# A change to a kernel

A Trainium2 kernel in raw Bass. Each change is traced through the code before it is run; then its result is given, and at the end why.

## The inputs

From the reference program:

~~~python
kernel_name = 'mk_early_fusion_d1_tok_img768_r4_8fd924'
~~~

The reference program's inputs, by name, type and shape:

~~~text
x: float32 [64, 96, 96, 3]
txt: float32 [64, 32, 192]
L0_tok_W: float32 [768, 192]
L0_tok_b: float32 [192]
L0_attn_Wq: float32 [192, 192]
L0_attn_Wk: float32 [192, 192]
L0_attn_Wv: float32 [192, 192]
L0_attn_Wo: float32 [192, 192]
L0_attn_proj: float32 [64, 16]
L0_ffn_in_weight: float32 [768, 192]
L0_ffn_in_bias: float32 [768]
L0_ffn_out_weight: float32 [768, 192]
~~~

## The kernel

This version passes the check below. Parts that the changes do not touch are left out, as marked.

~~~python
from contextlib import ExitStack
import numpy as np
import concourse.bass as bass
from concourse import mybir
from concourse.alu_op_type import AluOpType as ALU
F32 = mybir.dt.float32
F32R = mybir.dt.float32r
ACT = mybir.ActivationFunctionType
AX_X = mybir.AxisListType.X
P = 128
IMAGES, SIDE, CHANNELS, PATCH = 64, 96, 3, 16
GRID = SIDE // PATCH
PATCHES = GRID * GRID
TEXT = 32
SEQ = PATCHES + TEXT
DIM, HEADS = 192, 12
DH = DIM // HEADS
FEAT = 64
PATCH_DIM = PATCH * PATCH * CHANNELS
KC = PATCH_DIM // P
HID = 768
HC = HID // P
LN_EPS = 1e-5
KERNEL_EPS = 1e-4
REST = DIM - P
PAIRS = HEADS // 2
HALF = DIM // 2
VW = DH + 1
QUAD = 32
G = 4
GROUPS = IMAGES // G
GT = G * SEQ
EMB_TILES = IMAGES * PATCHES // P
SUB = 2
LOADS = 3
BODY = SUB * LOADS
ROUNDS = EMB_TILES // BODY
RING = 3
FT = 256
F_ITERS = IMAGES * SEQ // FT
TT = FT // P
def split_passes(hi0, lo0, hi1, lo1, x_hi0, x_lo0, x_st1):
    return [(hi0, x_hi0), (lo0, x_hi0), (hi0, x_lo0), (hi1, x_st1), (lo1, x_st1[0:REST])]
def since(value):
    return max(value, 0) if isinstance(value, int) else value
class Weights:
    def __init__(self, nc, ctx):
        def sb(name, shape, dt=F32):
            return ctx.enter_context(nc.sbuf_tensor(name, shape, dt))
# ... lines 50 to 61 left out
        self.w2_parts = sb("w2_parts", [P, HC, 2, DIM], F32R)
        self.b1 = sb("b1_sb", [P, HC])
class Embedding:
    def __init__(self, nc, ctx, raw, acc, x_tiles, tok_w, tok_b, patches):
        def sb(name, shape, dt=F32):
            return ctx.enter_context(nc.sbuf_tensor(name, shape, dt))
        def sem(name):
            return ctx.enter_context(nc.semaphore(name))
# ... lines 70 to 88 left out
    def sync_first(self, sp):
        def load(n):
            sp.dma_start(self.raw[n], self.x_tiles[n]).then_inc(self.loaded[n], 16)
        sp.dma_start(self.w_raw[:], self.tok_w.rearrange("(c p) n -> p c n", p=P)).then_inc(self.tok_w_in, 16)
        load(0)
        sp.dma_start(self.bias[:], self.tok_b.unsqueeze(0).to_broadcast([P, DIM])).then_inc(self.tok_b_in, 16)
        for n in range(1, LOADS):
            load(n)
    def sync_tile(self, sp, r, u, more=True):
        t = r * BODY + u
        if u % SUB == 0 and more:
            k = u // SUB
            sp.wait_ge(self.lo_done, t + SUB)
            sp.dma_start(self.raw[k], self.x_tiles[bass.ds(r * LOADS + (k + LOADS), 1)].squeeze(0)
                         ).then_inc(self.loaded[k], 16)
        sp.wait_ge(self.out_done, t + 1)
        sp.dma_start(self.patches[bass.ds(t * P, P), :], self.emb[:, u % RING]).then_inc(self.stored[u % RING], 16)
    def scalar_tile(self, act, r, u):
        t = r * BODY + u
        n, s = u // SUB, u % SUB
        if s == 0:
            act.wait_ge(self.loaded[n], 16 * (r + 1))
        act.wait_ge(self.mm_done, since(t - RING + 1))
        self.nc.scalar.activation(self.x_hi[:, u % RING], self.raw[n][:, :, s * P:(s + 1) * P],
                                  ACT.Copy).then_inc(self.hi_done, 1)
    def vector_first(self, dve):
        dve.wait_ge(self.tok_w_in, 16)
        self.nc.vector.tensor_copy(self.w_parts[:, :, 0], self.w_raw[:]).then_inc(self.w_split, 1)
        dve.wait_ge(self.w_split, 1)
        self.nc.vector.tensor_tensor(self.w_parts[:, :, 1], self.w_raw[:], self.w_parts[:, :, 0].bitcast(F32),
                                     ALU.subtract).then_inc(self.w_split, 1)
        dve.wait_ge(self.tok_b_in, 16)
    def vector_finish(self, dve, r, u):
        t, s = r * BODY + u, u % RING
        dve.wait_ge(self.mm_done, t + 1)
        dve.wait_ge(self.out_done, since(t - RING + 1))
        self.nc.vector.tensor_tensor(self.part[:, s], self.acc[s][:, DIM:2 * DIM], self.bias[:],
                                     ALU.add).then_inc(self.part_done, 1)
        dve.wait_ge(self.part_done, t + 1)
        dve.wait_ge(self.stored[s], 16 * (r * (BODY // RING) + u // RING))
        self.nc.vector.tensor_tensor(self.emb[:, s], self.acc[s][:, 0:DIM], self.part[:, s],
                                     ALU.add).then_inc(self.out_done, 1)
    def vector_tile(self, dve, r, u):
        t = r * BODY + u
        n, s = u // SUB, u % SUB
        dve.wait_ge(self.hi_done, t + 1)
        dve.wait_ge(self.mm_done, since(t - RING + 1))
        self.nc.vector.tensor_tensor(self.x_lo[:, u % RING], self.raw[n][:, :, s * P:(s + 1) * P],
                                     self.x_hi[:, u % RING].bitcast(F32), ALU.subtract).then_inc(self.lo_done, 1)
        if u > 0:
            self.vector_finish(dve, r, u - 1)
        elif not isinstance(r, int) or r > 0:
            self.vector_finish(dve, r - 1, BODY - 1)
    def tensor_tile(self, pe, r, u):
        t, s = r * BODY + u, u % RING
        pe.wait_ge(self.lo_done, t + 1)
        pe.wait_ge(self.out_done, since(t - RING + 1))
        for c in range(KC):
            self.nc.tensor.matmul(self.acc[s][:, 0:2 * DIM], self.x_hi[:, s, c],
                                  self.w_parts[:, c].rearrange("p k n -> p (k n)"),
                                  start=(c == 0), stop=False, skip_group_check=True)
            last = self.nc.tensor.matmul(self.acc[s][:, 0:DIM], self.x_lo[:, s, c], self.w_parts[:, c, 0],
                                         start=False, stop=(c == KC - 1), skip_group_check=True)
        last.then_inc(self.mm_done, 1)
    def rounds(self, eng, tile, between=lambda: None):
        for u in range(BODY):
            tile(eng, 0, u)
        between()
        with eng.Fori(1, ROUNDS - 1) as r:
            for u in range(BODY):
                tile(eng, r, u)
class FeedForward:
    def __init__(self, nc, ctx, w, e, banks, mixed, mixed_stored, out):
        def sb(name, shape, dt=F32):
            return ctx.enter_context(nc.sbuf_tensor(name, shape, dt))
        def sem(name):
            return ctx.enter_context(nc.semaphore(name))
        def cut(buffer, *sizes):
            letters = " ".join("abcd"[:len(buffer.shape) - 1])
            flat = buffer.rearrange(f"p {letters} -> p ({letters})")
            ends = np.cumsum(sizes)
            return [flat[:, int(end - size):int(end)] for size, end in zip(sizes, ends)]
        def rows(piece):
            return piece.rearrange("p (b d) -> p b d", b=TT)
# ... lines 173 to 215 left out
    def rows(self, dram, g):
        return dram[bass.ds(g * FT, FT), :].rearrange("(a p) d -> p a d", p=P)
    def pipeline(self, eng, cycle):
        def single(i):
            cycle(eng, i, i % 2, [0 <= i + d < F_ITERS for d in (-2, -1, 0, 1, 2)])
        single(2)
        with eng.Fori(3, F_ITERS - 3, 2) as i:
            cycle(eng, i, 1, [True] * 5)
            cycle(eng, i + 1, 0, [True] * 5)
        for i in range(F_ITERS - 2, F_ITERS + 2):
            single(i)
    def load(self, sp, g, par):
        if isinstance(g, int) and g < GROUPS:
            sp.wait_ge(self.mixed_stored, 16 * (g + 1))
        sp.wait_ge(self.xn_ready, since(TT * g))
        sp.dma_start(self.h_in[par][:], self.rows(self.rows_in, g)).then_inc(self.h_loaded, 16)
    def load_residual(self, sp, g):
        sp.wait_ge(self.part_ready, since(TT * g))
        sp.dma_start(self.h_res[:], self.rows(self.rows_in, g)).then_inc(self.res_loaded, 16)
    def root(self, pool, g, par):
        pool.wait_ge(self.moments, TT * (g + 1))
        pool.wait_ge(self.xn_ready, since(TT * g))
        self.nc.gpsimd.tensor_tensor(self.var_eps[:], self.bn_mv[par][:, :, 1], self.ln_eps[:],
                                     ALU.add).then_inc(self.var_ready, 1)
        pool.wait_ge(self.var_ready, g + 1)
        self.nc.gpsimd.tensor_tensor(self.rstd[:], self.var_eps[:], self.pow_tile[:], ALU.pow).then_inc(self.rstd_ready, 1)
    def transposed_hi(self, act, g, par):
        act.wait_ge(self.up_mm, since(HC * (g - 1)))
        act.wait_ge(self.x_transposed, 2 * g + 1)
        self.nc.scalar.activation(self.xt0[par][:, 0], self.tr[0][:, 0:FT], ACT.Copy).then_inc(self.xt_hi, 1)
        act.wait_ge(self.x_transposed, 2 * g + 2)
        self.nc.scalar.activation(self.xt1[par][0:REST], self.tr[1][0:REST, 0:FT], ACT.Copy).then_inc(self.xt_hi, 1)
    def take_moments(self, dve, g, par):
        dve.wait_ge(self.h_loaded, 16 * (g + 1))
        for b in range(TT):
            self.nc.vector.bn_stats(self.bn_st[:, b], self.h_in[par][:, b]).then_inc(self.stats, 1)
        dve.wait_ge(self.stats, TT * (g + 1))
        self.nc.vector.memset(self.carrier[:], 0.0)
        for b in range(TT):
            self.nc.vector.bn_aggr(self.bn_mv[par][:, b], self.bn_st[:, b]).then_inc(self.moments, 1)
    def norm(self, dve, g, par):
        dve.wait_ge(self.rstd_ready, g + 1)
        dve.wait_ge(self.x_transposed, since(2 * g))
        for b in range(TT):
            self.nc.vector.tensor_scalar(self.xn[:, b], self.h_in[par][:, b], self.bn_mv[par][:, b, 0:1],
                                         self.rstd[:, b:b + 1], ALU.subtract, ALU.mult).then_inc(self.xn_ready, 1)
    def transposed_lo(self, dve, g, par):
        dve.wait_ge(self.xt_hi, 2 * g + 1)
        self.nc.vector.tensor_tensor(self.xt0[par][:, 1], self.tr[0][:, 0:FT], self.xt0[par][:, 0].bitcast(F32),
                                ALU.subtract).then_inc(self.xt_lo, 1)
        dve.wait_ge(self.xt_hi, 2 * g + 2)
        self.nc.vector.tensor_tensor(self.xt1[par][REST:P], self.tr[1][0:REST, 0:FT], self.xt1[par][0:REST].bitcast(F32),
                                ALU.subtract).then_inc(self.xt_lo, 1)
    def residual(self, dve, g, par):
        dve.wait_ge(self.res_loaded, 16 * (g + 1))
        dve.wait_ge(self.res_ready, since(TT * g))
        dve.wait_ge(self.down_mm, HC * (g + 1))
        for b in range(TT):
            self.nc.vector.tensor_tensor(self.part[:, b], self.down[par][b][:, DIM:2 * DIM], self.h_res[:, b],
                                    ALU.add).then_inc(self.part_ready, 1)
        dve.wait_ge(self.part_ready, TT * (g + 1))
        dve.wait_ge(self.stored, since(16 * g))
        for b in range(TT):
            self.nc.vector.tensor_tensor(self.h_out[:, b], self.down[par][b][:, 0:DIM], self.part[:, b],
                                    ALU.add).then_inc(self.res_ready, 1)
    def transpose_x(self, pe, g):
        pe.wait_ge(self.xn_ready, TT * (g + 1))
        pe.wait_ge(self.xt_lo, since(2 * g))
        for cols, bank in ((slice(0, P), self.tr[0]), (slice(P, DIM), self.tr[1][0:REST])):
            for b in range(TT):
                last = self.nc.tensor.transpose(bank[:, b * P:(b + 1) * P], self.xn[:, b, cols], self.w.ident[:])
            last.then_inc(self.x_transposed, 1)
    def up_chunk(self, pe, g, par, c):
        if c == 0:
            pe.wait_ge(self.xt_lo, 2 * (g + 1))
        pe.wait_ge(self.gelu_done, since(HC * g + c - 1))
        pe.wait_ge(self.hid_hi_ready, since(HC * g + c - 1))
        s = slice(c * P, (c + 1) * P)
        ps5 = split_passes(self.w.w1a_hi[:, s], self.w.w1a_lo[:, s], self.w.w1b_hi[:, s], self.w.w1b_lo[0:REST, s],
                           self.xt0[par][:, 0], self.xt0[par][:, 1], self.xt1[par][:])
        for n, (wt, x) in enumerate(ps5):
            last = self.nc.tensor.matmul(self.up[c % 2][:, 0:FT], wt, x, start=(n == 0), stop=(n == 4))
        last.then_inc(self.up_mm, 1)
    def down_chunk(self, pe, g, par, c):
        if c == 0:
            pe.wait_ge(self.res_ready, since(TT * (g - 1)))
        pe.wait_ge(self.hid_lo_ready, HC * g + c + 1)
        for b in range(TT):
            t = slice(b * P, (b + 1) * P)
            self.nc.tensor.matmul(self.down[par][b][:, 0:2 * DIM], self.hid_hi[:, c, t],
                             self.w.w2_parts[:, c].rearrange("p k n -> p (k n)"),
                             start=(c == 0), stop=False, skip_group_check=True)
            last = self.nc.tensor.matmul(self.down[par][b][:, 0:DIM], self.hid_lo[:, c, t], self.w.w2_parts[:, c, 0],
                                    start=False, stop=(c == HC - 1), skip_group_check=True)
        last.then_inc(self.down_mm, 1)
    def gelu(self, act, g, c, prev):
        bank = self.up[c % 2][:, 0:FT]
        act.wait_ge(self.up_mm, HC * g + c + 1)
        if prev:
            act.wait_ge(self.hid_lo_ready, HC * (g - 1) + c + 1)
        self.nc.scalar.activation(self.hid[:, c], bank, ACT.Gelu, bias=self.w.b1[:, c:c + 1]
                                  ).then_inc(self.gelu_done, 1)
        if prev:
            act.wait_ge(self.down_mm, HC * (g - 1) + c + 1)
        self.nc.scalar.activation(self.hid_hi[:, c], bank, ACT.Gelu, bias=self.w.b1[:, c:c + 1]
                                  ).then_inc(self.hid_hi_ready, 1)
    def hidden_lo(self, dve, g, c, prev):
        dve.wait_ge(self.hid_hi_ready, HC * g + c + 1)
        if prev:
            dve.wait_ge(self.down_mm, HC * (g - 1) + c + 1)
        self.nc.vector.tensor_tensor(self.hid_lo[:, c], self.hid[:, c], self.hid_hi[:, c].bitcast(F32),
                                     ALU.subtract).then_inc(self.hid_lo_ready, 1)
    def sync_cycle(self, sp, i, par, exists):
        prev2, prev, cur, nxt, nxt2 = exists
        if nxt2:
            self.load(sp, i + 2, par)
        if prev:
            self.load_residual(sp, i - 1)
        if prev2:
            sp.wait_ge(self.res_ready, TT * (i - 1))
            sp.dma_start(self.rows(self.rows_out, i - 2), self.h_out[:]).then_inc(self.stored, 16)
    def gpsimd_cycle(self, pool, i, par, exists):
        prev2, prev, cur, nxt, nxt2 = exists
        if nxt2:
            self.root(pool, i + 2, par)
    def scalar_cycle(self, act, i, par, exists):
        prev2, prev, cur, nxt, nxt2 = exists
        if cur:
            for c in range(HC):
                self.gelu(act, i, c, prev)
                if c == 2 and nxt:
                    self.transposed_hi(act, i + 1, 1 - par)
    def vector_cycle(self, dve, i, par, exists):
        prev2, prev, cur, nxt, nxt2 = exists
        if nxt:
            self.norm(dve, i + 1, 1 - par)
        if prev2:
            self.residual(dve, i - 2, par)
        if cur:
            for c in range(HC):
                self.hidden_lo(dve, i, c, prev)
                if c == 2 and nxt:
                    self.transposed_lo(dve, i + 1, 1 - par)
                if c == 3 and nxt2:
                    self.take_moments(dve, i + 2, par)
    def tensor_cycle(self, pe, i, par, exists):
        prev2, prev, cur, nxt, nxt2 = exists
        for c in range(HC):
            if cur:
                self.up_chunk(pe, i, par, c)
            if prev:
                self.down_chunk(pe, i - 1, 1 - par, c)
            if c == 2 and nxt:
                self.transpose_x(pe, i + 1)
def all_phases(nc, w, x_tiles, tok_w, tok_b, w_all, proj_t, w1_t, b1, w2, txt, patches, mixed, out):
    with ExitStack() as ctx:
        def sb(name, shape, dt=F32):
            return ctx.enter_context(nc.sbuf_tensor(name, shape, dt))
        def ps(name, shape):
            return ctx.enter_context(nc.psum_tensor(name, shape, F32))
        def sem(name):
            return ctx.enter_context(nc.semaphore(name))
        eps_tile = sb("eps_tile", [P, 1])
        pow_tile = sb("pow_tile", [SEQ, G])
        ln_eps = sb("ln_eps", [SEQ, G])
        h_in = sb("h_in", [SEQ, G, DIM])
        bn_st = sb("bn_st", [SEQ, G, 6])
        bn_mv = sb("bn_mv", [SEQ, G, 2])
        var_eps = sb("var_eps", [SEQ, G])
        rstd = sb("rstd", [SEQ, G])
        carrier = sb("carrier", [1, 1])
        xn = sb("xn", [SEQ, G, DIM])
        xt0 = sb("xt0", [P, 2, GT], F32R)
        xt1 = sb("xt1", [P, GT], F32R)
        qk_hi = sb("qk_hi", [HALF, 4, GT], F32R)
        qk_lo = sb("qk_lo", [HALF, 4, GT], F32R)
        qk_sq = [sb(f"qk_sq{s}", [HALF, 4, GT]) for s in range(2)]
        stack = [sb(f"stack{s}", [3 * QUAD, 3, 4, GT], F32R) for s in range(2)]
        v_aug = [sb(f"v_aug{s}", [SEQ, G, HEADS, VW]) for s in range(2)]
        bounds = sb("bounds", [SEQ, G, P])
        stab_k = sb("stab_k", [P, G])
        bound_k = sb("bound_k", [FEAT, G, SEQ])
        nb_q = sb("nb_q", [P, GT], F32R)
        nb_k = sb("nb_k", [P, GT], F32R)
        qp = sb("qp", [P, PAIRS, GT])
        kp_all = sb("kp", [P, G, HEADS * FEAT])
        kp = kp_all[0:SEQ]
        context = sb("context", [P, G, PAIRS, 2 * VW])
        den = sb("den", [SEQ, G, HEADS])
        attn = sb("attn", [SEQ, G, DIM])
        ot0 = sb("ot0", [P, 2, GT], F32R)
        ot1 = sb("ot1", [P, GT], F32R)
        h_res = sb("h_res", [SEQ, G, DIM])
        h_out = sb("h_out", [SEQ, G, DIM])
        tr = [ps("tr0", [P, 512]), ps("tr1", [P, 512])]
        pj_banks = ps("pj", [P, 2, 512])
        pj = [pj_banks[:, 0], pj_banks[:, 1]]
        wide = ps("wide", [P, 4, 512])
        w0_raw, w1_raw, w1a_raw, w1b_raw = (kp_all[:, b] for b in range(G))
        w2_raw = qp[:].rearrange("p q t -> p (q t)")[:, 0:HC * DIM].rearrange("p (c n) -> p c n", c=HC)
        raw = [sb(f"emb_raw{n}", [P, KC, SUB * P])[:] for n in range(LOADS)]
        proj_raw = sb("proj_raw", [QUAD, P])
        proj_sc = sb("proj_sc", [QUAD, P])
        sel_raw = sb("sel_raw", [QUAD, HEADS // 2 * FEAT])
        e = Embedding(nc, ctx, raw, [wide[:, s] for s in range(RING)], x_tiles, tok_w, tok_b, patches)
        const_pool = sem("const_pool")
        proj_cleared = sem("proj_cleared")
        const_ready = sem("const_ready")
        att_raw_in = sem("att_raw_in")
        ffn_raw_in = sem("ffn_raw_in")
        att_weights = sem("att_weights")
        ffn_weights = sem("ffn_weights")
        h_loaded = sem("h_loaded")
        stats = sem("stats")
        moments = sem("moments")
        var_ready = sem("var_ready")
        rstd_ready = sem("rstd_ready")
        xn_ready = sem("xn_ready")
        x_transposed = sem("x_transposed")
        xt_hi = sem("xt_hi")
        xt_lo = sem("xt_lo")
        qk_mm = sem("qk_mm")
        qk_hi_ready = sem("qk_hi_ready")
        qk_sq_ready = sem("qk_sq_ready")
        qk_lo_ready = sem("qk_lo_ready")
        stacked = sem("stacked")
        v_mm = sem("v_mm")
        v_ready = sem("v_ready")
        dash_mm = sem("dash_mm")
        maxed = sem("maxed")
        diag_mm = sem("diag_mm")
        bounds_tr = sem("bounds_tr")
        stab_ready = sem("stab_ready")
        bound_k_ready = sem("bound_k_ready")
        nbk_hi = sem("nbk_hi")
        nbk_ready = sem("nbk_ready")
        nbq_hi = sem("nbq_hi")
        nbq_ready = sem("nbq_ready")
        fq_mm = sem("fq_mm")
        fk_mm = sem("fk_mm")
        qp_exp = sem("qp_exp")
        kp_exp = sem("kp_exp")
        qp_ready = sem("qp_ready")
        kp01_ready = sem("kp01_ready")
        kp23_ready = sem("kp23_ready")
        ctx_mm = sem("ctx_mm")
        ctx_ready = sem("ctx_ready")
        att_mm = sem("att_mm")
        den_ready = sem("den_ready")
        attn_ready = sem("attn_ready")
        o_transposed = sem("o_transposed")
        ot_hi = sem("ot_hi")
        ot_lo = sem("ot_lo")
        wo_mm = sem("wo_mm")
        res_loaded = sem("res_loaded")
        res_ready = sem("res_ready")
        h_stored = sem("h_stored")
        f = FeedForward(nc, ctx, w, e, (pj, [wide[:, 0], wide[:, 1]], [tr, [wide[:, 2], wide[:, 3]]]),
                        mixed, h_stored, out)
        block = ctx.enter_context(nc.Block())
        def tok(b):
            return slice(b * SEQ, (b + 1) * SEQ)
        def passes(c0, c1, x0, x1, t):
            return split_passes(w.w0_hi[:, c0:c1], w.w0_lo[:, c0:c1], w.w1_hi[:, c0:c1], w.w1_lo[0:REST, c0:c1],
                                x0[:, 0, t], x0[:, 1, t], x1[:, t])
        OUTPUT_BANKS = (2, 3, 0, 1)
        LAST_OUTPUT_BANKS = (2, 3, 2, 3)
        def feature_banks(b):
            return (wide[0:SEQ, 2:4], wide[0:SEQ, 0:2], pj_banks[0:SEQ], wide[0:SEQ, 2:4])[b][:, :, 0:3 * P]
        LOOP_FROM, LOOP_TO = 3, GROUPS - 3
        def pipeline(eng, emit):
            def single(i):
                emit(i, i % 2, [0 <= i + d < GROUPS for d in (-2, -1, 0, 1, 2)])
            for i in range(LOOP_FROM):
                single(i)
            with eng.Fori(LOOP_FROM, LOOP_TO - 1, 2) as i:
                emit(i, LOOP_FROM % 2, [True] * 5)
                emit(i + 1, (LOOP_FROM + 1) % 2, [True] * 5)
            for i in range(LOOP_TO, GROUPS):
                single(i)
        patch_rows = patches.rearrange("(b n) d -> b n d", n=PATCHES)
        @block.sync
        def _(sp):
            def load_tokens(g, dst, done):
                sp.dma_start(dst[0:PATCHES], patch_rows[bass.ds(g * G, G)].rearrange("b s d -> s b d")
                             ).then_inc(done, 16)
                sp.dma_start(dst[PATCHES:SEQ], txt[bass.ds(g * G, G)].rearrange("b s d -> s b d")
                             ).then_inc(done, 16)
            def load(g):
                sp.wait_ge(xn_ready, since(G * g))
                load_tokens(g, h_in, h_loaded)
            def load_residual(g):
                sp.wait_ge(res_ready, since(G * g))
                load_tokens(g, h_res, res_loaded)
            def store(g):
                sp.wait_ge(res_ready, G * (g + 1))
                sp.dma_start(mixed[bass.ds(g * G, G)].rearrange("b s d -> s b d"), h_out[:]).then_inc(h_stored, 16)
            def stack_up(g, par):
                sp.wait_ge(fq_mm, since(PAIRS * (g - 1)))
                sp.wait_ge(qk_hi_ready, 4 * (g + 1))
                for j in range(3):
                    for row in (0, 2):
                        sp.dma_start(stack[par][row * QUAD:(row + 1) * QUAD, j].bitcast(F32),
                                     qk_hi[j * QUAD:(j + 1) * QUAD].bitcast(F32)).then_inc(stacked, 16)
                sp.wait_ge(qk_lo_ready, 4 * (g + 1))
                for j in range(3):
                    sp.dma_start(stack[par][QUAD:2 * QUAD, j].bitcast(F32),
                                 qk_lo[j * QUAD:(j + 1) * QUAD].bitcast(F32)).then_inc(stacked, 16)
            e.sync_first(sp)
            sp.dma_start(w0_raw, w_all[0:P, :]).then_inc(att_raw_in, 16)
            sp.dma_start(w1_raw[0:REST], w_all[P:DIM, :]).then_inc(att_raw_in, 16)
            sp.dma_start(w1_raw[REST:P], w_all[P:DIM, :]).then_inc(att_raw_in, 16)
            sp.wait_ge(proj_cleared, 1)
            for r in range(2):
                sp.dma_start(proj_raw[r * DH:(r + 1) * DH, r * FEAT:(r + 1) * FEAT], proj_t).then_inc(att_raw_in, 16)
            def first_group():
                for s in range(2):
                    sp.wait_ge(e.stored[s], 16)
                load(0)
                sp.dma_start(w1a_raw, w1_t[0:P, :]).then_inc(ffn_raw_in, 16)
                sp.dma_start(w1b_raw[0:REST], w1_t[P:DIM, :]).then_inc(ffn_raw_in, 16)
                sp.dma_start(w1b_raw[REST:P], w1_t[P:DIM, :]).then_inc(ffn_raw_in, 16)
                sp.dma_start(w.b1[:], b1).then_inc(ffn_raw_in, 16)
                sp.dma_start(w2_raw, w2.rearrange("(c p) n -> p c n", p=P)).then_inc(ffn_raw_in, 16)
            e.rounds(sp, e.sync_tile, first_group)
            for u in range(BODY):
                e.sync_tile(sp, ROUNDS - 1, u, False)
                if u == 1:
                    load(1)
                if u == 4:
                    stack_up(0, 0)
            for s in range(RING):
                sp.wait_ge(e.stored[s], 16 * EMB_TILES // RING)
            load_residual(0)
            def emit(i, par, exists):
                prev2, prev, cur, nxt, nxt2 = exists
                if nxt2:
                    load(i + 2)
                elif nxt:
                    f.load(sp, 0, 0)
                if prev2:
                    store(i - 2)
                    load_residual(i - 1)
                if nxt:
                    stack_up(i + 1, 1 - par)
            pipeline(sp, emit)
            f.load(sp, 1, 1)
            f.load_residual(sp, 0)
            store(GROUPS - 2)
            load_residual(GROUPS - 1)
            f.load(sp, 2, 0)
            f.load(sp, 3, 1)
            store(GROUPS - 1)
            sp.wait_ge(h_stored, 16 * GROUPS)
            f.pipeline(sp, f.sync_cycle)
            sp.wait_ge(f.stored, 16 * F_ITERS)
        @block.gpsimd
        def _(pool):
            nc.gpsimd.memset(pow_tile[:], -0.5).then_inc(const_pool, 1)
            nc.gpsimd.memset(f.pow_tile[:], -0.5).then_inc(const_pool, 1)
            nc.gpsimd.memset(f.ln_eps[:], LN_EPS).then_inc(const_pool, 1)
            nc.gpsimd.memset(ln_eps[:], LN_EPS).then_inc(const_pool, 1)
            nc.gpsimd.memset(eps_tile[:], KERNEL_EPS).then_inc(const_pool, 1)
            for s in range(2):
                nc.gpsimd.memset(v_aug[s][:], 1.0).then_inc(const_pool, 1)
            nc.gpsimd.memset(bounds[:], 0.0).then_inc(const_pool, 1)
            nc.gpsimd.memset(context[:], 0.0).then_inc(const_pool, 1)
            nc.gpsimd.memset(proj_raw[:], 0.0).then_inc(proj_cleared, 1)
            steps = {}
            def chained(done, ins):
                steps[done] = steps.get(done, 0) + 1
                ins.then_inc(done, 1)
                pool.wait_ge(done, steps[done])
            chained(const_ready, nc.gpsimd.memset(w.ident[:], 1.0))
            chained(const_ready, nc.gpsimd.memset(sel_raw[:], -1.0))
            chained(const_ready, nc.gpsimd.memset(w.sel[:].bitcast(F32), 0.0))
            chained(const_ready, nc.gpsimd.memset(w.diag_w[:], 0.5 * DH ** -0.5))
            chained(const_ready, nc.gpsimd.affine_select(out=w.ident[:], in_=w.ident[:], compare_op=ALU.is_equal, fill=0.0,
                                                         base=0, pattern=[[-1, P]], channel_multiplier=1))
            chained(const_ready, nc.gpsimd.affine_select(out=sel_raw[:], in_=sel_raw[:], compare_op=ALU.is_ge, fill=0.0,
                                                         base=0, pattern=[[1, HEADS // 2 * FEAT]],
                                                         channel_multiplier=-FEAT))
            chained(const_ready, nc.gpsimd.affine_select(out=w.diag_w[:], in_=w.diag_w[:], compare_op=ALU.is_ge, fill=0.0,
                                                         base=0, pattern=[[-DH, QUAD]], channel_multiplier=1))
            chained(const_ready, nc.gpsimd.affine_select(out=sel_raw[:], in_=sel_raw[:], compare_op=ALU.is_ge, fill=0.0,
                                                         base=FEAT - 1, pattern=[[-1, HEADS // 2 * FEAT]],
                                                         channel_multiplier=FEAT))
            chained(const_ready, nc.gpsimd.affine_select(out=w.diag_w[:], in_=w.diag_w[:], compare_op=ALU.is_ge, fill=0.0,
                                                         base=DH - 1, pattern=[[DH, QUAD]], channel_multiplier=-1))
            for n in range(P // QUAD):
                half = (n % 2) * (HEADS // 2) * FEAT
                chained(const_ready, nc.gpsimd.tensor_copy(w.sel[n * QUAD:(n + 1) * QUAD, half:half + HEADS // 2 * FEAT],
                                                           sel_raw[:]))
            pool.wait_ge(att_raw_in, 16 * 5)
            splits = ((w0_raw, w.w0_hi[:], w.w0_lo[:]), (w1_raw, w.w1_hi[:], w.w1_lo[:]))
            for value, hi, lo in splits:
                chained(att_weights, nc.gpsimd.tensor_copy(hi, value))
                chained(att_weights, nc.gpsimd.tensor_tensor(lo, value, hi.bitcast(F32), ALU.subtract))
            chained(att_weights, nc.gpsimd.tensor_scalar(proj_sc[:], proj_raw[:], DH ** -0.25, None, ALU.mult))
            chained(att_weights, nc.gpsimd.tensor_copy(w.proj_st[0:QUAD], proj_sc[:]))
            chained(att_weights, nc.gpsimd.tensor_copy(w.proj_st[QUAD:2 * QUAD], proj_sc[:]))
            chained(att_weights, nc.gpsimd.tensor_tensor(w.proj_st[2 * QUAD:3 * QUAD], proj_sc[:],
                                                         w.proj_st[0:QUAD].bitcast(F32), ALU.subtract))
            def root(g):
                pool.wait_ge(moments, G * (g + 1))
                pool.wait_ge(xn_ready, since(G * g))
                nc.gpsimd.tensor_tensor(var_eps[:], bn_mv[:, :, 1], ln_eps[:], ALU.add).then_inc(var_ready, 1)
                pool.wait_ge(var_ready, g + 1)
                nc.gpsimd.tensor_tensor(rstd[:], var_eps[:], pow_tile[:], ALU.pow).then_inc(rstd_ready, 1)
            pool.wait_ge(const_pool, 9)
            root(0)
            pool.wait_ge(ffn_raw_in, 16 * 5)
            splits = ((w1a_raw, w.w1a_hi[:], w.w1a_lo[:]), (w1b_raw, w.w1b_hi[:], w.w1b_lo[:]),
                      (w2_raw, w.w2_parts[:, :, 0], w.w2_parts[:, :, 1]))
            for value, hi, lo in splits:
                chained(ffn_weights, nc.gpsimd.tensor_copy(hi, value))
                chained(ffn_weights, nc.gpsimd.tensor_tensor(lo, value, hi.bitcast(F32), ALU.subtract))
            root(1)
            def emit(i, par, exists):
                prev2, prev, cur, nxt, nxt2 = exists
                if nxt2:
                    root(i + 2)
                elif not nxt:
                    f.root(pool, 0, 0)
                if cur:
                    for b in (2, 3):
                        pool.wait_ge(kp_exp, G * i + b + 1)
                        nc.gpsimd.tensor_tensor(kp[:, b], kp[:, b],
                                                eps_tile[0:SEQ].to_broadcast([SEQ, HEADS * FEAT]),
                                                ALU.add).then_inc(kp23_ready, 1)
                    for p in range(PAIRS):
                        pool.wait_ge(qp_exp, PAIRS * i + p + 1)
                        nc.gpsimd.tensor_tensor(qp[:, p], qp[:, p], eps_tile[:].to_broadcast([P, GT]),
                                                ALU.add).then_inc(qp_ready, 1)
            pipeline(pool, emit)
            for g in (1, 2, 3):
                f.root(pool, g, g % 2)
            f.pipeline(pool, f.gpsimd_cycle)
        @block.scalar
        def _(act):
            def transposed_hi(g):
                act.wait_ge(v_mm, since(G * g))
                act.wait_ge(x_transposed, 2 * g + 1)
                nc.scalar.activation(xt0[:, 0], pj[1][:, 0:GT], ACT.Copy).then_inc(xt_hi, 1)
                act.wait_ge(x_transposed, 2 * g + 2)
                nc.scalar.activation(xt1[0:REST], pj[0][0:REST, 0:GT], ACT.Copy).then_inc(xt_hi, 1)
            def qk_parts(g, par, chunks):
                if chunks[0] == 0:
                    act.wait_ge(stacked, since(16 * 9 * g))
                    act.wait_ge(diag_mm, since(g - 1))
                for c in chunks:
                    act.wait_ge(qk_mm, 4 * g + c + 1)
                    nc.scalar.activation(qk_hi[:, c], pj[c % 2][0:HALF, 0:GT],
                                         ACT.Copy).then_inc(qk_hi_ready, 1)
                    nc.scalar.activation(qk_sq[par][:, c], pj[c % 2][0:HALF, 0:GT],
                                         ACT.Square).then_inc(qk_sq_ready, 1)
            def exp_k(g):
                act.wait_ge(ctx_mm, since(G * g))
                for b in range(G):
                    act.wait_ge(fk_mm, G * g + b + 1)
                    nc.scalar.activation(kp[:, b].rearrange("p (a c) -> p a c", a=2), feature_banks(b),
                                         ACT.Exp).then_inc(kp_exp, 1)
            def exp_q(g, pairs):
                act.wait_ge(att_mm, since(G * g))
                for p in pairs:
                    act.wait_ge(fq_mm, PAIRS * g + p + 1)
                    nc.scalar.activation(qp[:, p], wide[:, p % 4, 0:GT], ACT.Exp).then_inc(qp_exp, 1)
            def copy_context(g, n):
                if n == 0:
                    act.wait_ge(att_mm, since(G * g))
                act.wait_ge(ctx_mm, G * g + 2 * n + 2)
                for r in range(2):
                    rows, cols = slice(r * FEAT, (r + 1) * FEAT), slice(r * VW, (r + 1) * VW)
                    nc.scalar.activation(
                        context[rows, 2 * n:2 * n + 2, :, cols],
                        tr[n][rows, 0:2 * PAIRS * 2 * VW].rearrange(
                            "p (b q c) -> p b q c", b=2, q=PAIRS)[:, :, :, cols],
                        ACT.Copy).then_inc(ctx_ready, 1)
            def copy_values(g, par, b):
                act.wait_ge(v_mm, G * g + b + 1)
                if b == 0:
                    act.wait_ge(ctx_mm, since(G * (g - 1)))
                nc.scalar.activation(v_aug[par][:, b, :, 0:DH],
                                     pj[b % 2][0:SEQ, 0:DIM].rearrange("p (h d) -> p h d", h=HEADS),
                                     ACT.Copy).then_inc(v_ready, 1)
            def output_hi(g):
                act.wait_ge(wo_mm, since(G * g))
                act.wait_ge(o_transposed, 2 * g + 1)
                nc.scalar.activation(ot0[:, 0], pj[1][:, 0:GT], ACT.Copy).then_inc(ot_hi, 1)
                act.wait_ge(o_transposed, 2 * g + 2)
                nc.scalar.activation(ot1[0:REST], pj[0][0:REST, 0:GT], ACT.Copy).then_inc(ot_hi, 1)
            e.rounds(act, e.scalar_tile)
            for u in range(BODY):
                e.scalar_tile(act, ROUNDS - 1, u)
                if u == 2:
                    transposed_hi(0)
                if u == 4:
                    qk_parts(0, 0, (0, 1))
            qk_parts(0, 0, (2, 3))
            act.wait_ge(const_pool, 9)
            act.wait_ge(ffn_weights, 6)
            def emit(i, par, exists):
                prev2, prev, cur, nxt, nxt2 = exists
                if prev:
                    copy_context(i - 1, 0)
                if cur:
                    for b in range(G):
                        copy_values(i, par, b)
                if nxt:
                    transposed_hi(i + 1)
                elif cur:
                    f.transposed_hi(act, 0, 0)
                if prev:
                    copy_context(i - 1, 1)
                if nxt:
                    qk_parts(i + 1, 1 - par, range(4))
                if cur:
                    exp_k(i)
                    exp_q(i, (0, 1))
                if prev:
                    output_hi(i - 1)
                if cur:
                    exp_q(i, (2, 3, 4, 5))
            pipeline(act, emit)
            g = GROUPS - 1
# ... lines 741 to 756 left out
        def _(dve):
            def take_moments(g):
                dve.wait_ge(h_loaded, 32 * (g + 1))
                for b in range(G):
                    nc.vector.bn_stats(bn_st[:, b], h_in[:, b]).then_inc(stats, 1)
                dve.wait_ge(stats, G * (g + 1))
                nc.vector.memset(carrier[:], 0.0)
                for b in range(G):
                    nc.vector.bn_aggr(bn_mv[:, b], bn_st[:, b]).then_inc(moments, 1)
            def norm(g):
                dve.wait_ge(rstd_ready, g + 1)
                dve.wait_ge(x_transposed, since(2 * g))
                for b in range(G):
                    nc.vector.tensor_scalar(xn[:, b], h_in[:, b], bn_mv[:, b, 0:1], rstd[:, b:b + 1],
                                            ALU.subtract, ALU.mult).then_inc(xn_ready, 1)
            def transposed_lo(g):
                dve.wait_ge(xt_hi, 2 * g + 1)
                nc.vector.tensor_tensor(xt0[:, 1], pj[1][:, 0:GT], xt0[:, 0].bitcast(F32),
                                        ALU.subtract).then_inc(xt_lo, 1)
                dve.wait_ge(xt_hi, 2 * g + 2)
                nc.vector.tensor_tensor(xt1[REST:P], pj[0][0:REST, 0:GT], xt1[0:REST].bitcast(F32),
                                        ALU.subtract).then_inc(xt_lo, 1)
            def qk_rests(g, chunks):
                for c in chunks:
                    dve.wait_ge(qk_sq_ready, 4 * g + c + 1)
                    nc.vector.tensor_tensor(qk_lo[:, c], pj[c % 2][0:HALF, 0:GT],
                                            qk_hi[:, c].bitcast(F32), ALU.subtract).then_inc(qk_lo_ready, 1)
            def maxima(g, b):
                if b == 0:
                    dve.wait_ge(bounds_tr, since(g))
                for t in range(2):
                    dve.wait_ge(dash_mm, 8 * g + 2 * b + t + 1)
                    nc.vector.tensor_reduce(
                        bounds[:, b, 2 * t * QUAD:2 * (t + 1) * QUAD].rearrange(
                            "p (a h) -> p a h", a=2)[:, :, 0:HEADS // 2],
                        wide[0:SEQ, 2 * t:2 * t + 2, 0:3 * P].rearrange("p a (h m) -> p a h m", m=FEAT),
                        AX_X, ALU.max).then_inc(maxed, 1)
# ... lines 794 to 812 left out
            def bound_of_q(g):
                dve.wait_ge(fq_mm, since(PAIRS * g))
                nc.vector.tensor_copy(nb_q[0:FEAT], wide[0:FEAT, 0, 0:GT]).then_inc(nbq_hi, 1)
                dve.wait_ge(nbq_hi, g + 1)
                nc.vector.tensor_tensor(nb_q[FEAT:P], wide[0:FEAT, 0, 0:GT], nb_q[0:FEAT].bitcast(F32),
                                        ALU.subtract).then_inc(nbq_ready, 1)
            def add_eps(g):
                for b in range(2):
                    dve.wait_ge(kp_exp, G * g + b + 1)
                    nc.vector.tensor_scalar(kp[:, b], kp[:, b], KERNEL_EPS, None, ALU.add).then_inc(kp01_ready, 1)
# ... lines 823 to 836 left out
            def output_lo(g):
                dve.wait_ge(wo_mm, since(G * g))
                dve.wait_ge(ot_hi, 2 * g + 1)
                nc.vector.tensor_tensor(ot0[:, 1], pj[1][:, 0:GT], ot0[:, 0].bitcast(F32),
                                        ALU.subtract).then_inc(ot_lo, 1)
                dve.wait_ge(ot_hi, 2 * g + 2)
                nc.vector.tensor_tensor(ot1[REST:P], pj[0][0:REST, 0:GT], ot1[0:REST].bitcast(F32),
                                        ALU.subtract).then_inc(ot_lo, 1)
            def residual(g, banks):
                dve.wait_ge(res_loaded, 32 * (g + 1))
                dve.wait_ge(h_stored, since(16 * g))
                for b in range(G):
                    dve.wait_ge(wo_mm, G * g + b + 1)
                    nc.vector.tensor_tensor(h_out[:, b], wide[0:SEQ, banks[b], 0:DIM], h_res[:, b],
                                            ALU.add).then_inc(res_ready, 1)
            e.vector_first(dve)
            e.rounds(dve, e.vector_tile)
            take_moments(0)
            for u in range(BODY):
# ... lines 856 to 926 left out
        def _(pe):
            def transpose_x(g):
                pe.wait_ge(xn_ready, G * (g + 1))
                pe.wait_ge(v_ready, since(G * g))
                for cols, out in ((slice(0, P), pj[1]), (slice(P, DIM), pj[0][0:REST])):
                    for b in range(G):
                        last = nc.tensor.transpose(out[:, tok(b)], xn[:, b, cols], w.ident[0:SEQ, 0:SEQ])
                    last.then_inc(x_transposed, 1)
            def project_qk(g, chunks):
                for c in chunks:
                    if c == 0:
                        pe.wait_ge(xt_lo, 2 * (g + 1))
                    if c >= 2:
                        pe.wait_ge(qk_lo_ready, 4 * g + c - 1)
                    ps5 = passes(c * HALF, (c + 1) * HALF, xt0, xt1, slice(0, GT))
                    for n, (wt, x) in enumerate(ps5):
                        last = nc.tensor.matmul(pj[c % 2][0:HALF, 0:GT], wt, x, start=(n == 0), stop=(n == 4))
                    last.then_inc(qk_mm, 1)
            def values(g, b):
                if b < 2:
                    pe.wait_ge(qk_lo_ready, 4 * g + b + 3)
                else:
                    pe.wait_ge(v_ready, G * g + b - 1)
                ps5 = passes(2 * DIM, 3 * DIM, xt0, xt1, tok(b))
                for n, (wt, x) in enumerate(ps5):
                    last = nc.tensor.matmul(pj[b % 2][0:SEQ, 0:DIM], x, wt, start=(n == 0), stop=(n == 4))
                last.then_inc(v_mm, 1)
# ... lines 954 to 967 left out
            def attend(g, b):
                if b == 0:
                    pe.wait_ge(qp_ready, PAIRS * (g + 1))
                if b % 2 == 0:
                    pe.wait_ge(ctx_ready, 4 * g + b + 2)
                for p in range(PAIRS):
                    o = (b % 2) * PAIRS * 2 * VW + p * 2 * VW
                    last = nc.tensor.matmul(tr[b // 2][0:SEQ, o:o + 2 * VW],
                                            qp[:, p, tok(b)], context[:, b, p], start=True, stop=True)
                last.then_inc(att_mm, 1)
            def transpose_o(g):
                pe.wait_ge(attn_ready, G * (g + 1))
                for cols, out in ((slice(0, P), pj[1]), (slice(P, DIM), pj[0][0:REST])):
                    for b in range(G):
                        last = nc.tensor.transpose(out[:, tok(b)], attn[:, b, cols], w.ident[0:SEQ, 0:SEQ])
                    last.then_inc(o_transposed, 1)
            def dash(g, par, b):
                for t in range(2):
                    if b:
                        pe.wait_ge(maxed, 8 * g + 2 * (b - 1) + t + 1)
                    for p in range(PAIRS):
                        c, j = 2 * t + p // 3, p % 3
                        last = nc.tensor.matmul(wide[0:SEQ, c, j * P:(j + 1) * P],
                                                stack[par][:, j, c, tok(b)], w.proj_st[:], start=True, stop=True)
                    last.then_inc(dash_mm, 1)
            def diag_of(g, par):
                pe.wait_ge(maxed, 8 * g + 7)
                for c in range(4):
                    last = nc.tensor.matmul(wide[c * QUAD:(c + 1) * QUAD, 0, 0:GT], w.diag_w[:], qk_sq[par][:, c],
                                            start=True, stop=(c >= 2), skip_group_check=True)
                last.then_inc(diag_mm, 1)
            def transpose_bounds(g):
                pe.wait_ge(maxed, 8 * g + 8)
                for b in range(G):
                    nc.tensor.matmul(wide[0:2 * QUAD, 0, tok(b)], bounds[:, b, 0:2 * QUAD], w.ident[0:SEQ, 0:SEQ],
                                     start=False, stop=True, skip_group_check=True)
                    last = nc.tensor.matmul(wide[2 * QUAD:P, 1, tok(b)], bounds[:, b, 2 * QUAD:P],
                                            w.ident[0:SEQ, 0:SEQ], start=True, stop=True)
                last.then_inc(bounds_tr, 1)
            def output(g, b, bank):
                if b == 0:
                    pe.wait_ge(ot_lo, 2 * (g + 1))
                ps5 = passes(3 * DIM, 4 * DIM, ot0, ot1, tok(b))
                for n, (wt, x) in enumerate(ps5):
                    last = nc.tensor.matmul(wide[0:SEQ, bank, 0:DIM], x, wt, start=(n == 0), stop=(n == 4))
                last.then_inc(wo_mm, 1)
            def features_k(g, par, nxt):
                for b in range(G):
                    if b == 0:
                        pe.wait_ge(nbk_ready, g + 1)
                    if b == 1:
                        pe.wait_ge(nbq_ready, g + 1)
                    if b == 2 and nxt:
                        pe.wait_ge(qk_lo_ready, 4 * (g + 2))
                    if b == 2 and not nxt:
                        pe.wait_ge(f.xt_lo, 2)
                    if b == 3:
# ... lines 1025 to 1035 left out
            def features_q(g, par, pairs):
                for p in pairs:
                    if p in (0, 2):
                        pe.wait_ge(kp_exp, G * g + 2 + p)
                    if p >= 4:
                        pe.wait_ge(qp_exp, PAIRS * g + p - 3)
                    nc.tensor.matmul(wide[:, p % 4, 0:GT], w.proj_st[:], stack[par][:, p % 3, p // 3],
                                     start=True, stop=False)
                    nc.tensor.matmul(wide[:, p % 4, 0:GT], w.sel[:, p * P:(p + 1) * P], nb_q[:], start=False,
                                     stop=True).then_inc(fq_mm, 1)
            pe.wait_ge(e.w_split, 2)
            e.rounds(pe, e.tensor_tile)
            for u in range(BODY):
                e.tensor_tile(pe, ROUNDS - 1, u)
# ... lines 1050 to 1155 left out
def build_program(nc, x_tiles, txt, tok_w, tok_b, w_all, proj_t, w1_t, b1, w2, out):
    patches = nc.dram_tensor("patches", (IMAGES * PATCHES, DIM), F32, kind="Internal").ap()
    mixed = nc.dram_tensor("mixed", (IMAGES, SEQ, DIM), F32, kind="Internal").ap()
    with ExitStack() as ctx:
        w = Weights(nc, ctx)
        all_phases(nc, w, x_tiles, tok_w, tok_b, w_all, proj_t, w1_t, b1, w2, txt, patches, mixed, out)
def kernel(**inputs):
    import concourse.bacc as bacc
# ... lines 1164 to 1167 left out
    layout = {
# ... lines 1169 to 1173 left out
        "proj_t": a["L0_attn_proj"].T,
        "w1_t": a["L0_ffn_in_weight"].T,
        "b1": a["L0_ffn_in_bias"].reshape(HC, P).T,
        "w2": a["L0_ffn_out_weight"],
    }
    nc = bacc.Bacc("TRN2", target_bir_lowering=False, num_devices=1)
    arrays, args = {}, []
    for name, value in layout.items():
        arrays[name] = np.ascontiguousarray(value)
        args.append(nc.dram_tensor(name, arrays[name].shape, F32, kind="ExternalInput").ap())
    out = nc.dram_tensor("out", (IMAGES, SEQ, DIM), F32, kind="ExternalOutput").ap()
# ... lines 1185 to 1188 left out
~~~

## The check

Each version is built for the chip and then run in the instruction-level simulator with its race detector on. The run must end, and the outputs must be finite and agree with the reference within bounds. A version can fail by a data race, a semaphore race, a deadlock, NaN or inf, wrong values, a read of memory that it has not written, or a refusal by the build. The simulator fills memory that was never written with NaN and refuses most reads of bytes that still belong to an earlier tile.

## Change 1, to the kernel above

~~~diff
--- before.py
+++ after.py
@@ -532,12 +532,18 @@
                 for s in range(2):
                     sp.wait_ge(e.stored[s], 16)
                 load(0)
-                sp.dma_start(w1a_raw, w1_t[0:P, :]).then_inc(ffn_raw_in, 16)
-                sp.dma_start(w1b_raw[0:REST], w1_t[P:DIM, :]).then_inc(ffn_raw_in, 16)
-                sp.dma_start(w1b_raw[REST:P], w1_t[P:DIM, :]).then_inc(ffn_raw_in, 16)
-                sp.dma_start(w.b1[:], b1).then_inc(ffn_raw_in, 16)
-                sp.dma_start(w2_raw, w2.rearrange("(c p) n -> p c n", p=P)).then_inc(ffn_raw_in, 16)
-            e.rounds(sp, e.sync_tile, first_group)
+            def tile_and_weights(sp, r, u):
+                e.sync_tile(sp, r, u)
+                first = isinstance(r, int)
+                if first and u == 1:
+                    sp.dma_start(w1a_raw, w1_t[0:P, :]).then_inc(ffn_raw_in, 16)
+                if first and u == 3:
+                    sp.dma_start(w1b_raw[0:REST], w1_t[P:DIM, :]).then_inc(ffn_raw_in, 16)
+                    sp.dma_start(w1b_raw[REST:P], w1_t[P:DIM, :]).then_inc(ffn_raw_in, 16)
+                if first and u == 5:
+                    sp.dma_start(w.b1[:], b1).then_inc(ffn_raw_in, 16)
+                    sp.dma_start(w2_raw, w2.rearrange("(c p) n -> p c n", p=P)).then_inc(ffn_raw_in, 16)
+            e.rounds(sp, tile_and_weights, first_group)
             for u in range(BODY):
                 e.sync_tile(sp, ROUNDS - 1, u, False)
                 if u == 1:
~~~

### Trace

1. The diff in order.
 - In `first_group`, five DMA starts are removed: to `w1a_raw`, `w1b_raw[0:REST]`, `w1b_raw[REST:P]`, `w.b1` and `w2_raw`, all on semaphore `ffn_raw_in`. The two waits on `e.stored[s]` and `load(0)` stay.
 - A new function `tile_and_weights(sp, r, u)` calls `e.sync_tile(sp, r, u)`. When `r` is a Python int, it also starts one load after tile 1, two after tile 3 and two after tile 5.
 - `e.rounds` on the sync engine receives `tile_and_weights` in place of `e.sync_tile`. The tail at `ROUNDS - 1` still calls `e.sync_tile` directly.
 - No PSUM bank, shape or allocation is altered.

2. Loop counts. EMB_TILES = 64 * 36 / 128 = 18, BODY = 6 and ROUNDS = 3. `rounds` runs `tile(eng, 0, u)` for u = 0..5, then `between()`, then `with eng.Fori(1, ROUNDS - 1)`, which is Fori(1, 2), a single trip at r = 1. The end is exclusive: in the attention pipeline `Fori(LOOP_FROM, LOOP_TO - 1, 2)` is Fori(3, 12, 2), giving 3, 5, 7, 9, 11, and the singles resume at 13. Tiles 12..17 come from the tail loop.

3. Can the new condition fire more than once? In round 0, `r` is the literal 0, so `first` is true and u = 1, 3, 5 give 1 + 2 + 2 = 5 loads. In the Fori body the loop value would have to be an int for a repeat. The body is traced once and must stand for a runtime loop. The kernel already separates the cases this way: `since` tests `isinstance(value, int)`, and `vector_tile` has `elif not isinstance(r, int) or r > 0`. The tail passes int 2, but calls `e.sync_tile`, not the wrapper. Total: five loads.

4. Semaphore total. Five increments of 16 give 80, and the gpsimd line is `pool.wait_ge(ffn_raw_in, 16 * 5)`. Could partial completions of several in-flight DMAs meet this wait early? The Trainium skill's page on DMA warns of exactly that for two DMAs sharing a semaphore when the wait is for an intermediate count. Here the wait is for the whole sum, which is reached only when every engine of every one of the five DMAs has posted. The wider spread of issue times does not alter that.

5. Who else uses the destination bytes? `w0_raw, w1_raw, w1a_raw, w1b_raw = (kp_all[:, b] for b in range(G))`. With 768 floats each, the element ranges per partition are 0..767, 768..1535, 1536..2303 and 2304..3071. At the moved load to slot 2, gpsimd may still be reading slots 0 and 1 in the `att_weights` splits, and the loads into slots 0 and 1 may still be in flight. The bytes are disjoint. The halves `[0:REST]` and `[REST:P]` of slot 3 are partitions 0..63 and 64..127, also disjoint.

6. `w2_raw` is the first HC * DIM = 1152 elements of the 6 * 272 = 1632 elements per partition in `qp`. Does anything touch `qp` or `kp_all` during round 0? The gpsimd memsets cover `pow_tile`, `f.pow_tile`, the eps tiles, `v_aug`, `bounds`, `context`, `proj_raw`, `w.ident`, `sel_raw`, `w.sel` and `w.diag_w`; none is `qp` or `kp`. Embedding work in round 0 touches `raw`, `w_raw`, `w_parts`, `bias`, `x_hi`, `x_lo`, `part`, `emb` and the `wide` banks.

7. Could an embedding buffer be an alias of `qp` or `kp_all`? Part of `__init__` is left out. `Embedding(nc, ctx, raw, [wide...], x_tiles, tok_w, tok_b, patches)` receives neither buffer. `raw` is built from its own `emb_raw{n}` tensors, and the local `sb` there enters new tensors in the long-lived `ctx`. So `w_raw`, loaded first on the sync queue, has no route to these bytes in the printed arguments. `FeedForward` is likewise handed `w` and `e`, not `qp` or `kp_all`.

8. Did the removed position supply an ordering? The five loads formerly followed `sp.wait_ge(e.stored[s], 16)` for s = 0, 1. Those waits protect the DRAM read in `load(0)`: group 0 takes 144 rows of `patches`, inside tiles 0 and 1 (rows 0..255). Both waits still stand directly before `load(0)`. The weight loads read only external inputs `w1_t`, `b1` and `w2`, which nothing writes. No store of `emb` has to precede them.

9. Is the wait for stores 0 and 1 still exact? `stored[0]` also receives the store of tile 3. That store needs `out_done` 4, and the vector engine waits `stored[0]` >= 16 * (0 + 3 // 3) = 16 before writing `emb` for tile 3. Hence tile 0's store has fully landed before tile 3's increments begin. For `stored[1]`, tile 4 follows the same pattern. The new loads increment none of these.

10. First consumers of the loaded data. The splits on gpsimd read `w1a_raw`, `w1b_raw` and `w2_raw` after the wait for 80. `w.b1` is read by `gelu` on scalar; scalar waits `ffn_weights` >= 6 before its pipeline, and those six chained operations come after gpsimd's wait for 80. The data arrives no later in dependency terms than before, and every read stays behind a completion wait.

11. Later overwriters. `exp_k` writes `kp` and `exp_q` writes `qp` on scalar, both inside `emit`, after `act.wait_ge(ffn_weights, 6)`. Each `chained` op increments on completion, so the reads of all three staging regions are finished by then. Moving the DMA writes earlier cannot bring them behind these writes. The printed gpsimd eps additions on `kp` and `qp` also follow `root(1)` and wait on `kp_exp` and `qp_exp`.

12. Can the sync queue stall differently? After tile 1 the queue has passed `out_done` >= 2; the weight DMA start carries no wait. Next, `sync_tile(0, 2)` waits `lo_done` >= 4, then `out_done` >= 3. Tile 3 needs x_hi slot 0 free (`mm_done` >= 1) and `loaded[1]` at 16, whose DMA was started in `sync_first`. After tile 3 two starts follow, then `sync_tile(0, 4)` waits `lo_done` >= 6, which needs `loaded[2]`, also from `sync_first`.

13. Last tile of round 0: `out_done` >= 6 needs `vector_finish(0, 5)`, called by `vector_tile` at r = 1, u = 0. That needs `hi_done` >= 7, hence `loaded[0]` >= 32, whose reload was started at `sync_tile(0, 0)`. It is ahead of the wait on the queue, so no cycle arises. The last two weight loads come after this wait and before `first_group`; gpsimd blocks no round on `ffn_raw_in`, since the embedding path uses sync, scalar, vector and tensor only. `root(0)` waits `moments`, from `take_moments(0)` after the rounds, fed by `load(0)`.

14. Operands: the same DRAM and SBUF access patterns are used with the same engine, so legality does not change. `rounds` calls `tile(eng, r, u)` with three arguments, matching the wrapper, and `more` keeps its default True. Names `w1a_raw`, `w1b_raw`, `w2_raw` and `ffn_raw_in` are all bound before the block. Vector and tensor lines are left out in places; the verdict does not rest on them.

15. Weighing. The riskiest new access is the earlier DMA into `kp_all[:, 2]` and `qp` during round 0; it is closed by the disjoint slots of `kp_all`, the absence of an earlier user of `qp`, and `pool.wait_ge(ffn_raw_in, 16 * 5)` before the first read. What remains is an unseen alias in left-out lines, or a loop value that is an int, both unlikely. The forecast is a pass.

Verdict before the run: it passes the check (chance of passing: 95 in 100).

### Result

The version failed with a data race.

~~~text
RaceCondition: Single-core race (core 0)
READ(kp) without proper synchronization with prior op WRITE(kp) that updates ffn_raw_in to 96, but this READ only waited on ffn_raw_in >= 80. The prior op is SDMA packets on HWDGE queue of SP (qSPDynamicHW) engines 0,1,2,3,4,5,6,7,8,9,10,11,12,13,14,15 (#29 on engine 0).
Prior Instruction I-102 :  SP DMACopy out=[dt.float32@kp_set+1536:[[3072, 128], [1, 768]]] in=[dt.float32@w1_t_set:[[768, 128], [1, 768]]] queue=qSPDynamicHW mode=Copy oob_is_err=True cce_op=AluOpType.bypass single_packet=False ant_dge_precooked=True  update:S[ffn_raw_in]+=16
Current Instruction I-528 :  PL TensorCopy wait:S[ffn_raw_in]>=80 out=[dt.float32r@w1a_hi_set:[[768, 128], [1, 768]]] in=[dt.float32@kp_set+1536:[[3072, 128], [1, 768]]]  update:S[ffn_weights]++1
~~~

## Trying a fix

The message pairs the prior op I-102, the SP load into `w1a_raw` (offset 1536), which takes `ffn_raw_in` to 96, with the gpsimd copy I-528, which waited only for 80. The five loads of round 0 are 1 + 2 + 2 and give 5 * 16 = 80. A value of 96 needs a sixth increment, and the load into `w1a_raw` is the first that a repeat would start. `rounds` calls the wrapper again inside `Fori(1, ROUNDS - 1)`, a single trip, and `first = isinstance(r, int)` never asks which round it is. So that trip likely hands over the plain int 1, against step 3, and u = 1 reloads bytes that gpsimd may be reading. The repair chosen here starts each load once and keeps the total at 80. Raising the wait would leave the duplicates, so the round test is mended.

~~~diff
--- before.py
+++ after.py
@@ -535,5 +535,5 @@
             def tile_and_weights(sp, r, u):
                 e.sync_tile(sp, r, u)
-                first = isinstance(r, int)
+                first = isinstance(r, int) and r == 0
                 if first and u == 1:
                     sp.dma_start(w1a_raw, w1_t[0:P, :]).then_inc(ffn_raw_in, 16)
~~~

With `r == 0` required, neither an int 1 nor a runtime loop value starts a load, so `ffn_raw_in` ends at 80 and the gpsimd wait counts every increment. The loads stay spread over round 0, as the change intended. The staging bytes have no printed user before the splits, and `exp_k` and `exp_q` write after `ffn_weights` reaches 6. What remains is an unseen user of `kp_all` or `qp` in a left-out line, which is a small risk. Chance of passing: 95 in 100.

The patched version passed the check.

The run confirms that the failure came from loads issued for an int `r` other than 0, and that five increments meet the wait for 80. The simulator shows this, while the patched version was not run on a chip. The patch cures the fault and adds no wait. It gives up nothing of the change: the five loads stay spread over round 0. That no left-out line uses `kp_all` or `qp` earlier stays unproven.

## Why change 1 failed

The rule behind the message: a read must be ordered after a write to its bytes, here by a wait that covers the write's increment, unless that write is ordered after the read. The second load into `w1a_raw` was ordered neither before nor after the gpsimd copy. Before the change, the five loads stood in `first_group`, which `rounds` calls once as `between()`. The wait `16 * 5` was therefore the whole sum, whatever type the loop value had.

On a chip the harm is unclear and not run. The second set writes the same values from unchanged inputs. However, the Trainium skill's page on DMA warns that DMAs in flight on one semaphore can fill each other's count, and 80 is now an intermediate value.

The trace in hindsight. Step 3 went wrong. It says "The body is traced once and must stand for a runtime loop" and takes from that that `r` is no int at r = 1. Step 2 had just worked out Fori(1, 2), one trip, where a constant can stand for the index. That case was not checked.

The printed code gave a warning. `vector_tile` writes `not isinstance(r, int) or r > 0`, so it tests the value as well as the type, and the tail passes int 2. Being an int therefore never identified round 0. Assuming an int at r = 1 and recounting gives ten loads and 160 against the wait `16 * 5`.

Step 4's "whole sum", step 10's "every read stays behind a completion wait" and step 13's account of only round 0's loads fall with step 3. Step 11 also reasons about one set of loads only. Step 15 named "a loop value that is an int" as a remaining risk, but called it unlikely without counting its effect. Its claim that `pool.wait_ge(ffn_raw_in, 16 * 5)` closes the access to `kp_all[:, 2]` and `qp` is false for the same reason; it holds in the patched version, which has one set of loads.

To carry over. When one-time DMAs move into a body shared by peeled rounds and a `Fori`, require the guard to hold in one round only. A test of the index's type alone does not ensure that. Recount the semaphore total with the loop index taken as a plain int, above all when the loop has one trip.
